# A change to a kernel

A Trainium2 kernel in raw Bass. Each change is traced through the code before it is run; then its result is given, and at the end why.

## The inputs

From the reference program:

~~~python
kernel_name = 'mk_xattn_seq_d1_seqx_r4_9cd3ae'
~~~

The reference program's inputs, by name, type and shape:

~~~text
x: float32 [8, 256, 512]
ctx_2048: float32 [8, 256, 512]
mask_BxS2_bf1: bool [8, 256]
L0_xattn_ln1_w: float32 [512]
L0_xattn_ln1_b: float32 [512]
L0_xattn_q_w: float32 [512, 512]
L0_xattn_q_b: float32 [512]
L0_xattn_k_w: float32 [512, 512]
L0_xattn_k_b: float32 [512]
L0_xattn_v_w: float32 [512, 512]
L0_xattn_v_b: float32 [512]
L0_xattn_cproj_w: float32 [512, 512]
L0_xattn_cproj_b: float32 [512]
L0_xattn_ln2_w: float32 [512]
L0_xattn_ln2_b: float32 [512]
L0_xattn_fc_w: float32 [512, 2048]
L0_xattn_fc_b: float32 [2048]
L0_xattn_proj_w: float32 [2048, 512]
L0_xattn_proj_b: float32 [512]
~~~

## The kernel

This version passes the check below. Parts that the changes do not touch are left out, as marked.

~~~python
import numpy as np
import concourse.bass as bass
from concourse import mybir
from contextlib import ExitStack
fp32 = mybir.dt.float32
fp32r = mybir.dt.float32r
bf16 = mybir.dt.bfloat16
fp16 = mybir.dt.float16
u8 = mybir.dt.uint8
ALU = mybir.AluOpType
ACT = mybir.ActivationFunctionType
AX = mybir.AxisListType
def xattn_kernel(nc, x, ctx_in, mask, ln1_w, ln1_b, q_w, q_b, k_w, k_b, v_w, v_b, c_w, c_b,
                 ln2_w, ln2_b, fc_w, fc_b, proj_w, proj_b, out):
    B, LQ, D = x.shape
    LK = ctx_in.shape[1]
    H, HD = 16, 32
    INNER = fc_w.shape[1]
    P = 128
    KT = D // P
    TT = LQ // P
    KC = LK // P
    GH = P // HD
    NG = H // GH
    GROUPS = B * NG
# ... lines 26 to 28 left out
    CHUNKS = B * LQ // CW
    VW = 1 + 3 * HD
    VW_LO = 1 + 2 * HD
    SCALE = float(HD) ** -0.5
# ... lines 33 to 40 stand in the diff
        def sb(name, shape, dt, offset):
            return nc.alloc_sbuf_tensor_at(name, shape, dt, offset=offset)
        BASE = 16512
        KB = 1024
        hidden = sb("hidden", [P, B * TT, D], fp32, BASE)
        C0 = BASE + 32 * KB
        ident = sb("ident", [P, P], fp32, C0)
        cols = sb("cols", [P, 6 * KT + FT], fp32, C0 + 512)
        maskcol = sb("maskcol", [P, B * KC], fp32, C0 + 704)
        maskcol_raw = sb("maskcol_raw", [P, B * KC], u8, C0 + 768)
        stats = sb("stats", [P, 2, 6], fp32, C0 + 800)
        mv = sb("mv", [P, 2, 2], fp32, C0 + 864)
        rstd = sb("rstd", [P, 2], fp32, C0 + 896)
        mhalf = sb("mhalf", [P, 2], fp32, C0 + 928)
        vareps = sb("vareps", [P, 2], fp32, C0 + 960)
        maskbias = sb("maskbias", [P, KC], fp32, C0 + 992)
        scratch = sb("scratch", [P, 1], fp32, C0 + 1024)
        act_scratch = sb("act_scratch", [P, 1], fp32, C0 + 672)
        R0 = C0 + 1056
        w_att = sb("w_att", [P, 4, 2, KT, D], fp32r, R0)
        w_att_raw = sb("w_att_raw", [P, 4, 2, KT, D], fp32, R0)
        A1 = R0 + 64 * KB
        stacks = sb("stacks", [P, H, 2, LQ], fp32r, A1)
        qst, kst = stacks[:, :, 0], stacks[:, :, 1]
        A2 = A1 + 32 * KB
        att_t = sb("att_t", [P, 2, KT, LQ], fp32r, A2)
        p32 = sb("p32", [P, 2, 2 * LQ], fp32, A2 + 8 * KB)
        p_hi = sb("p_hi", [P, 8, 2 * LQ], fp16, A2 + 12 * KB)
        p_lo = sb("p_lo", [P, 8, 2 * LQ], fp16, A2 + 20 * KB)
        vparts = sb("vparts", [P, KC, H, VW], bf16, A2 + 28 * KB)
        A3 = R0 + 131 * KB
        xs = sb("xs", [P, 2, KT, LQ], fp32r, A3)
        cs = sb("cs", [P, 2, KT, LK], fp32r, A3 + 8 * KB)
        ctx_sb = sb("ctx_sb", [P, KC, D], fp32, A3 + 16 * KB)
        xn = sb("xn", [P, 2, TT, D // 2], fp32, A3 + 20 * KB)
        x_t = sb("x_t", [P, KT, LQ], fp32, A3 + 20 * KB)
        qk = sb("qk", [P, 4, LQ], fp32r, A3 + 24 * KB)
# ... lines 78 to 90 stand in the diff
        w_mlp = [sb(f"w_mlp{i}", [P, 4, D], fp32r, R0 + 8 * KB * i) for i in range(FT)]
        w_mlp_raw = [sb(f"w_mlp_raw{i}", [P, 4, D], fp32, R0 + 8 * KB * i) for i in range(FT)]
        y_hi = sb("y_hi", [P, KT, CW], fp32r, A3)
        y_lo = sb("y_lo", [P, KT, CW], fp32r, A3 + 8 * KB)
        yn = sb("yn", [P, 2, D], fp32, A3 + 16 * KB)
        y_t = sb("y_t", [P, KT, CW], fp32, A3 + 20 * KB)
        h32 = sb("h32", [P, 2, CW], fp32, A3 + 28 * KB)
        h_hi = sb("h_hi", [P, 2, CW], fp32r, A3 + 32 * KB)
# ... lines 99 to 105 stand in the diff
        ST, MX, PV, MS = 0, 2, 4, 6
        QLO, KHI, QHI, KLO = range(4)
        HIGH, LOW = (QHI, KHI), (QLO, KLO)
        ACC, FC, TR = (0, 1, 6, 7), 2, 4
        def turned(c, t):
            return psum[:, (FC if isinstance(c, int) and c == 0 else TR) + t % 2, :]
        names = """x_loaded ctx_loaded ln1_loaded qkb_loaded small_loaded mlp_columns_loaded mask_stored out_stored
# ... lines 113 to 119 stand in the diff
            w2_hi w2_lo fc_mm proj_mm y_tr y_affine y_normed y_hi_done y_lo_done h_done h_hi_done h_lo_done
            pb_loaded pb_added out_added y_stats y_mv y_var y_rstd""".split()
        s = {n: ctx.enter_context(nc.semaphore(n)) for n in names}
        wqk_loaded = [ctx.enter_context(nc.semaphore(f"wqk_loaded{c}")) for c in range(NG)]
        w2_loaded = [ctx.enter_context(nc.semaphore(f"w2_loaded{i}")) for i in range(FT)]
        stack_filled = [s["stack_filled0"], s["stack_filled1"]]
        SMALL = 2 * 16
        FILLS = (4 + 1) * 16
        def wait(eng, sem, value):
            if not isinstance(value, int) or value > 0:
                eng.wait_ge(s[sem] if isinstance(sem, str) else sem, value)
        def batch(b):
            return not isinstance(b, int) or 0 <= b < B
        def group(G):
            return not isinstance(G, int) or 0 <= G < GROUPS
        USES = [("qk", 0), ("ctx", 0), ("ctx", 1), ("m", 0), ("c", 1),
                ("qk", 1), ("m", 1), ("att", 0), ("att", 1), ("v", 0),
                ("qk", 2), ("m", 2), ("v", 1),
                ("qk", 3), ("m", 3), ("c", 0), ("x", 0), ("x", 1)]
        def emptied(it, kind, n):
            if kind in ("qk", "m"):
# ... lines 141 to 147 stand in the diff
            return {"v": ("v_added", b * 2 + (n + 1)), "att": ("att_lo_done", b * 2 + (n + 1)),
                    "c": ("hidden_added", b * 2 + (n + 1)), "x": (("x_affine_act", "x_affine_dve")[n], b * 2 + 2),
                    "ctx": ("ctx_lo_done", b * 2 + (n + 1))}[kind]
        def bank_of(it, kind, n):
            k = USES.index((kind, n))
# ... lines 153 to 158 left out
        def in_bank(kind, n):
            return psum[:, MS + USES.index((kind, n)) % 2, :]
# ... lines 161 to 199 left out
        def _(sp):
            def address_follows():
                sp.wait_ge(s["pool_consts"], 1)
            def load_x(b):
                if not isinstance(b, int) or b > 0:
                    wait(sp, "x_loaded", b * 16)
# ... lines 206 to 208 left out
            def load_ctx(b):
                if not isinstance(b, int) or b > 0:
                    wait(sp, "ctx_tr", b * 2)
                    address_follows()
                sp.dma_start(ctx_sb[:, :, :], x_rows(ctx_in, b)).then_inc(s["ctx_loaded"], 16)
# ... lines 214 to 216 left out
            def load_small(dst, src, sem):
                with nc.allow_non_contiguous_dma(reason="per-partition vectors, a few KB"):
                    sp.dma_start(dst, src).then_inc(s[sem], 16)
# ... lines 220 to 226 left out
            load_small(cols[:, LN1W:LN1W + KT], column(ln1_w), "ln1_loaded")
            load_small(cols[:, LN1B:LN1B + KT], column(ln1_b), "ln1_loaded")
            load_ctx(0)
            load_qk_piece(0)
            load_small(mrow_raw[:, :], mask, "maskrow_loaded")
            load_small(cols[:, QB:QB + KT], column(q_b), "qkb_loaded")
            load_small(cols[:, KB_:KB_ + KT], column(k_b), "qkb_loaded")
            sp.dma_start(w_att_raw[:, 2, 1, :, :], v_w.rearrange("(k p) n -> p k n", p=P)).then_inc(s["wv_loaded"], 16)
            for c in range(1, NG):
                load_qk_piece(c)
            load_small(maskcol_raw[:, :], mask.rearrange("b (c p) -> p (b c)", p=P), "maskcol_loaded")
            sp.dma_start(w_att_raw[:, 3, 1, :, :], c_w.rearrange("(k p) n -> p k n", p=P)).then_inc(s["wc_loaded"], 16)
# ... lines 239 to 246 stand in the diff
                if g == 0 and batch(it + 2) and not (isinstance(it, int) and it == -1):
                    load_x(it + 2)
                if g == 1 and batch(it + 2):
                    load_ctx(it + 2)
                if group(G):
                    scratch_rows = qk_rows[(g + 3) % 2]
                    filled = stack_filled[(g + 3) % 2]
                    wait(sp, filled, fills_upto(G - 2, (g + 3) % 2))
                    address_follows()
                    wait(sp, "qk_lo_done", (G + 1) * 2)
                    sp.dma_start(scratch_rows, qk[:, :, :].bitcast(fp32).rearrange("p n q -> p (n q)")).then_inc(s["qk_stored"], 16)
# ... lines 258 to 271 stand in the diff
                    for r, first in ((1, QHI), (2, QLO)):
                        sp.dma_start(stacks[HD * r:HD * r + HD, slot, :, :].rearrange("d h n q -> d h (n q)").bitcast(fp32),
                                     by_dim[:, :, first * LQ:(first + 2) * LQ]).then_inc(filled, 16)
                    for n, part in enumerate((QHI, KHI)):
                        sp.dma_start(stacks[0:HD, slot, n, :].bitcast(fp32),
                                     by_dim[:, :, part * LQ:(part + 1) * LQ]).then_inc(filled, 16)
            def load_tile(i):
                sp.dma_start(w_mlp_raw[i][:, 1, :].rearrange("p (k f) -> p k f", k=KT),
                             fc_w[:, i * P:(i + 1) * P].rearrange("(k p) f -> p k f", p=P)).then_inc(w2_loaded[i], 16)
                sp.dma_start(w_mlp_raw[i][:, 3, :], proj_w[i * P:(i + 1) * P, :]).then_inc(w2_loaded[i], 16)
            def tail(it, g):
                if it == B - 1 and g == 0:
                    wait(sp, "qk_proj", GROUPS)
                    wait(sp, "v_proj", B * 2)
# ... lines 286 to 289 left out
            wait(sp, "c_proj", B * 2)
            sp.dma_start(pb_bc[:, :], proj_b.rearrange("(o n) -> o n", o=1).to_broadcast([P, D])).then_inc(s["pb_loaded"], 16)
            for i in range(6, FT):
                load_tile(i)
            def store(c, first):
                for t in range(CH):
                    wait(sp, "out_added", c * CH + (t + 1))
# ... lines 297 to 299 left out
                    sp.dma_start(rows, src).then_inc(s["out_stored"], 16)
# ... lines 301 to 304 left out
            sp.wait_ge(s["out_stored"], 16 * B * TT)
        @block.gpsimd
        def _(pool):
# ... lines 308 to 312 left out
            def repeated(v):
                return v.rearrange("(o n) -> o n", o=1).to_broadcast([P, D])
            pool.memset(ident[:, :], 0.0).then_inc(s["ident_zero"], 1)
            pool.wait_ge(s["ident_zero"], 1)
            pool.affine_select(out=ident[:, :], in_=ident[:, :], compare_op=ALU.not_equal, fill=1.0,
# ... lines 318 to 329 stand in the diff
            def constants():
                small(vb_bc[:, :], repeated(v_b), "small_loaded")
                small(cb_bc[:, :], repeated(c_b), "small_loaded")
# ... lines 333 to 336 left out
            def split_weight_lo(n):
                pool.wait_ge(s["w_hi_act"], n - 1)
                pool.tensor_tensor(w_att[:, n, 1, :, :], w_att_raw[:, n, 1, :, :], w_att[:, n, 0, :, :].bitcast(fp32),
                                   ALU.subtract).then_inc(s["w_lo_pool"], 1)
            def step(it, g):
                G = it * NG + g
                for u in range(4):
                    if u == 2 and g == 2 and batch(it + 2):
                        inverse_std(it + 2, TT, "ln_var", "ln_rstd")
                    if u == 2 and g == 0 and batch(it - 1):
                        b = it - 1
                        wait(pool, "pv_taken", (b + 1) * 16)
                        for t in range(TT):
                            a = att[:, t, :].rearrange("p (h d) -> p h d", h=H)
                            pool.tensor_tensor(a, a, rl[:, t, :].rearrange("p (h o) -> p h o", o=1).to_broadcast([P, H, HD]),
                                               ALU.mult).then_inc(s["att_normed"], 1)
                    if group(G):
                        wait(pool, "p_hi_done", (G * 4) + (u + 1))
                        wait(pool, "pv_mm", (G - 1) * 2)
                        slot = (g % 2) * 4 + u
                        pool.tensor_tensor(p_lo[:, slot, :], p32[:, u % 2, :], p_hi[:, slot, :],
                                           ALU.subtract).then_inc(s["p_lo_done"], 1)
                if g == 1 and batch(it + 1):
                    b = it + 1
                    wait(pool, "x_normed", (b + 1) * 2)
                    wait(pool, "small_loaded", SMALL)
                    for t in range(TT):
                        h = hidden_tile(b * TT + t)
                        pool.tensor_tensor(h, h, cb_bc[:, :], ALU.add).then_inc(s["cb_added"], 1)
# ... lines 366 to 373 left out
            def pb(j):
                wait(pool, "y_normed", j + 1)
                h = hidden_tile(j)
                pool.tensor_tensor(h, h, pb_bc[:, :], ALU.add).then_inc(s["pb_added"], 1)
# ... lines 378 to 387 left out
        def _(act):
            act.wait_ge(s["ident_ready"], 1)
            act.activation(act_scratch[:, :], ident[:, 0:1], ACT.Exp)
            def qk_weights_hi(c):
                act.wait_ge(wqk_loaded[c], 32)
                for n in range(2):
                    act.activation(w_att[:, n, 0, :, c * P:(c + 1) * P], w_att_raw[:, n, 1, :, c * P:(c + 1) * P],
                                   ACT.Copy).then_inc(s["w_hi_qk"], 1)
            def weights_hi(n, sem):
                act.wait_ge(s[sem], 16)
                act.activation(w_att[:, n, 0, :, :], w_att_raw[:, n, 1, :, :], ACT.Copy).then_inc(s["w_hi_act"], 1)
            qk_weights_hi(0)
            def weights():
                weights_hi(2, "wv_loaded")
                for c in range(1, NG):
                    qk_weights_hi(c)
                act.wait_ge(s["qkb_loaded"], 32)
            def exps(it, g, u):
                G = it * NG + g
                if not group(G):
                    return
                kc = u % KC
                n = G * 4 + u
                wait(act, "st_mm", n + 1)
                wait(act, "p_lo_done", n - 1)
                act.activation(p32[:, u % 2, :], psum[:, ST + kc, :], ACT.Exp, bias=maskbias[:, kc:kc + 1], scale=SCALE32)
                wait(act, "pv_mm", (G - 1) * 2)
                act.activation(p_hi[:, (g % 2) * 4 + u, :], psum[:, ST + kc, :], ACT.Exp, bias=maskbias[:, kc:kc + 1],
                               scale=SCALE32).then_inc(s["p_hi_done"], 1)
            def context_hi(it, j):
                b = it + 1
                wait(act, "ctx_tr", b * 2 + (j + 1))
# ... lines 420 to 426 stand in the diff
                act.activation(v1[:, :, :], v32[:, :, :], ACT.Copy).then_inc(s["v1_cast"], 1)
            def values_cast(b, part):
                wait(act, "v_rest", b + 1)
                wait(act, "pv_mm", b * 8)
                lo = 1 + HD * part
                act.activation(vparts[:, :, :, lo:lo + HD], (v32 if part else v1)[:, :, :].rearrange("p c (h d) -> p c h d", h=H),
                               ACT.Copy).then_inc(s["v_cast"], 1)
            def qk_high(it, g):
                G = it * NG + g + 3
                if group(G):
                    wait(act, "qk_proj", G + 1)
                    wait(act, "qk_stored", G * 16)
                    for n, col in ((0, QB), (1, KB_)):
                        act.activation(qk[:, HIGH[n], :], in_bank("qk", g)[:, n * LQ:(n + 1) * LQ], ACT.Identity,
                                       bias=cols[:, col + (g + 3) % NG:col + (g + 3) % NG + 1]).then_inc(s["qk_hi_done"], 1)
            def maxima_out(it, g):
# ... lines 443 to 456 stand in the diff
                act.activation(xs[:, 0, :, :], x_t[:, :, :], ACT.Copy).then_inc(s["x_hi_done"], 1)
            def affine_x(b):
                if isinstance(b, int) and b == 0:
                    act.wait_ge(s["ln1_loaded"], 32)
                wait(act, "x_tr", b * 2 + 1)
                wait(act, "x_hi_done", b)
                wait(act, "x_lo_done", b)
                for k in range(2):
                    act.activation(x_t[:, k, :], in_bank("x", 0)[:, k * LQ:(k + 1) * LQ], ACT.Identity,
                                   scale=cols[:, LN1W + k:LN1W + k + 1],
                                   bias=cols[:, LN1B + k:LN1B + k + 1]).then_inc(s["x_affine_act"], 1)
            def mask_columns(b):
                wait(act, "p_hi_done", b * 16)
                cut = slice(b * KC, (b + 1) * KC) if isinstance(b, int) else bass.ds(b * KC, KC)
                act.activation(maskbias[:, :], maskcol[:, cut], ACT.Copy).then_inc(s["maskbias_ready"], 1)
            def step(it, g):
                if g == 0 and batch(it):
                    wait(act, "maskbias_ready", it + 1)
                qk_high(it, g)
                if isinstance(it, int) and (it, g) == (-1, 1):
                    weights_hi(3, "wc_loaded")
                    act.wait_ge(s["mask_ready"], 3)
                    mask_columns(0)
                if isinstance(it, int) and (it, g) == (-1, 0):
                    x_hi(0)
                if g == 0:
                    if batch(it + 1):
                        context_hi(it, 0)
                    exps(it, g, 0)
                    if batch(it + 1):
# ... lines 487 to 489 left out
                    if batch(it + 1) and not (isinstance(it, int) and it == -1):
                        x_hi(it + 1)
                    if batch(it):
                        values_cast(it, 1)
                if g == 1:
# ... lines 495 to 502 stand in the diff
                    maxima_out(it, g)
                if g == 3:
# ... lines 505 to 507 left out
                if g == 3 and batch(it + 2):
                    affine_x(it + 2)
                exps(it, g, 2)
                exps(it, g, 3)
                if g == 0 and batch(it):
                    values_cast(it, 0)
                if g == 2 and batch(it + 1):
                    first_part(it + 1)
                if g == 3 and batch(it + 1) and not (isinstance(it, int) and it == -1):
                    mask_columns(it + 1)
            def affine(c, j, t):
                wait(act, "y_tr", j + 1)
                wait(act, "y_lo_done", (j - t))
                for k in range(KT):
                    act.activation(y_t[:, k, t * P:(t + 1) * P], turned(c, t)[:, k * P:(k + 1) * P], ACT.Identity,
                                   scale=cols[:, LN2W + k:LN2W + k + 1],
                                   bias=cols[:, LN2B + k:LN2B + k + 1]).then_inc(s["y_affine"], 1)
            def gelu(F, f):
                wait(act, "fc_mm", F + 1)
                wait(act, "h_lo_done", F - 1)
                act.activation(h32[:, f % 2, :], psum[:, FC + f % 2, :], ACT.Gelu_apprx_tanh,
                               bias=cols[:, FCB + f:FCB + f + 1]).then_inc(s["h_done"], 1)
            def tail(it, g):
                if (it, g) == (B - 1, 2):
                    act.wait_ge(s["mlp_columns_loaded"], 3 * 16)
                    wait(act, "x_lo_done", B)
# ... lines 534 to 537 left out
                if it == B and g == 1:
                    wait(act, "v_split", B)
# ... lines 540 to 552 left out
        def _(dve):
            def qk_weights_lo(c):
                for n in range(2):
                    dve.wait_ge(s["w_hi_qk"], 2 * c + n + 1)
                    piece = w_att[:, n, :, :, c * P:(c + 1) * P]
                    dve.tensor_tensor(piece[:, 1], w_att_raw[:, n, 1, :, c * P:(c + 1) * P], piece[:, 0].bitcast(fp32),
                                      ALU.subtract).then_inc(s["w_lo_dve"], 1)
            def first_weights_lo():
                qk_weights_lo(0)
                dve.wait_ge(s["maskrow_loaded"], 16)
                dve.tensor_scalar(maskrow[:, 1, :], mrow_raw[:, :], MASKED, -MASKED, ALU.mult, ALU.add).then_inc(s["mask_ready"], 1)
            def weights_lo():
                dve.wait_ge(s["w_hi_act"], 1)
                dve.tensor_tensor(w_att[:, 2, 1, :, :], w_att_raw[:, 2, 1, :, :], w_att[:, 2, 0, :, :].bitcast(fp32),
                                  ALU.subtract).then_inc(s["w_lo_v"], 1)
                for c in range(1, NG):
                    qk_weights_lo(c)
            def mask_columns():
                dve.wait_ge(s["small_loaded"], SMALL)
                dve.wait_ge(s["maskcol_loaded"], 16)
                dve.tensor_scalar(maskcol[:, :], maskcol_raw[:, :], SCALE32 * MASKED, -SCALE32 * MASKED,
                                  ALU.mult, ALU.add).then_inc(s["mask_ready"], 1)
                dve.wait_ge(s["mask_ready"], 2)
                dve.tensor_scalar_add(maskcol[:, :], maskcol[:, :], PSHIFT).then_inc(s["mask_ready"], 1)
            def maximum(it, g, heads):
                G = it * NG + g + 2
# ... lines 579 to 596 stand in the diff
                for t, j in enumerate(tiles):
                    dve.bn_stats(stats[:, t, :], hidden_tile(j)).then_inc(s[stats_sem], 1)
                wait(dve, stats_sem, (b + 1) * n)
# ... lines 600 to 604 left out
            def add_hidden(it, t):
# ... lines 606 to 609 left out
                dve.tensor_tensor(h, in_bank("c", t), h, ALU.add).then_inc(s["hidden_added"], 1)
            def add_values(it, t):
# ... lines 612 to 614 left out
                dve.tensor_tensor(v32[:, t, :], in_bank("v", t), vb_bc[:, :], ALU.add).then_inc(s["v_added"], 1)
            def low_parts(it, g):
                G = it * NG + g + 3
                if group(G):
                    wait(dve, "qk_hi_done", (G + 1) * 2)
                    for n, col in ((0, QB), (1, KB_)):
                        piece = slice(n * LQ, (n + 1) * LQ)
                        dve.scalar_tensor_tensor(out=qk[:, LOW[n], :], in0=in_bank("qk", g)[:, piece],
                                                 scalar=cols[:, col + (g + 3) % NG:col + (g + 3) % NG + 1],
                                                 in1=qk[:, HIGH[n], :].bitcast(fp32), op0=ALU.add,
                                                 op1=ALU.subtract).then_inc(s["qk_lo_done"], 1)
            v_heads = v32[:, :, :].rearrange("p c (h d) -> p c h d", h=H)
            def affine_x(b):
# ... lines 628 to 632 left out
                for k in range(2):
                    dve.tensor_scalar(x_t[:, 2 + k, :], in_bank("x", 1)[:, k * LQ:(k + 1) * LQ],
                                      cols[:, LN1W + 2 + k:LN1W + 3 + k], cols[:, LN1B + 2 + k:LN1B + 3 + k],
                                      ALU.mult, ALU.add).then_inc(s["x_affine_dve"], 1)
            def x_lo(b):
                wait(dve, "x_hi_done", b + 1)
                dve.tensor_tensor(xs[:, 1, :, :], x_t[:, :, :], xs[:, 0, :, :].bitcast(fp32),
                                  ALU.subtract).then_inc(s["x_lo_done"], 1)
            def context_lo(it, j):
                b = it + 1
# ... lines 643 to 654 stand in the diff
                    h0 = GH * ((g - 1) % NG)
                    dve.tensor_reduce(out=att[:, t, h0 * HD:(h0 + GH) * HD].rearrange("p (h d) -> p h d", h=GH),
                                      in_=rows[:, :, 1:VW].rearrange("p h (s d) -> p h d s", s=3),
                                      axis=AX.X, op=ALU.add).then_inc(s["pv_taken"], 1)
                    dve.reciprocal(rl[:, t, h0:h0 + GH], rows[:, :, 0]).then_inc(s["pv_taken"], 1)
            def step(it, g):
                low_parts(it, g)
                if isinstance(it, int) and (it, g) == (-1, 1):
                    mask_columns()
                if isinstance(it, int) and (it, g) == (-1, 0):
                    x_lo(0)
                if g == 0 and batch(it + 1):
                    context_lo(it, 0)
                    context_lo(it, 1)
                if g == 3 and batch(it + 2):
# ... lines 670 to 674 left out
                    for t in range(TT):
                        dve.tensor_scalar(xn[:, :, t, :], hidden_tile(b * TT + t).rearrange("p (j d) -> p j d", j=2), mv[:, t, 0:1], rstd[:, t:t + 1],
                                          ALU.subtract, ALU.mult).then_inc(s["x_normed"], 1)
                if isinstance(it, int) and (it, g) == (B - 1, 3):
# ... lines 679 to 685 stand in the diff
                    wait(dve, "v_cast", it * 2 + 1)
                    for kc in range(KC):
                        ins = dve.tensor_tensor(vparts[:, kc, :, 1 + 2 * HD:VW], v_heads[:, kc],
# ... lines 689 to 701 stand in the diff
                    wait(dve, "ln_rstd", b)
                    wait(dve, "x_normed", b * 2)
                    statistics(b, [b * TT + t for t in range(TT)], "ln_stats", "ln_mv", "ln_var")
                if g in (1, 2) and batch(it + 1):
                    add_values(it, g - 1)
                last = isinstance(it, int) and (it, g) == (B - 1, 0)
# ... lines 708 to 720 left out
                if g == 3 and batch(it + 1):
                    wait(dve, "v1_cast", it + 2)
                    dve.tensor_tensor(v32[:, :, :], v32[:, :, :], v1[:, :, :], ALU.subtract).then_inc(s["v_rest"], 1)
            def weights(i):
# ... lines 725 to 727 left out
                dve.tensor_tensor(w_mlp[i][:, 1::2, :], w_mlp_raw[i][:, 1::2, :], w_mlp[i][:, 0::2, :].bitcast(fp32),
                                  ALU.subtract).then_inc(s["w2_lo"], 1)
# ... lines 730 to 733 left out
            def ln2_norm(j, t):
                wait(dve, "y_rstd", j + 1)
                wait(dve, "y_tr", j - 1)
                dve.tensor_scalar(yn[:, t % 2, :], hidden_tile(j), mv[:, 0, 0:1], rstd[:, 0:1],
                                  ALU.subtract, ALU.mult).then_inc(s["y_normed"], 1)
            def split_y(c):
                wait(dve, "y_affine", (c + 1) * CH * KT)
                wait(dve, "fc_mm", c * FT)
                for k in range(KT):
                    dve.tensor_copy(y_hi[:, k, :], y_t[:, k, :]).then_inc(s["y_hi_done"], 1)
                    wait(dve, "y_hi_done", c * KT + (k + 1))
                    dve.tensor_tensor(y_lo[:, k, :], y_t[:, k, :], y_hi[:, k, :].bitcast(fp32),
                                      ALU.subtract).then_inc(s["y_lo_done"], 1)
# ... lines 747 to 753 left out
            def tail(it, g):
# ... lines 755 to 766 left out
                if (it, g) == (B, 1):
                    weights(2)
                    wait(dve, "att_tr", B * 2)
# ... lines 770 to 772 left out
            def add_out(c):
                for t in range(CH):
# ... lines 775 to 777 left out
                    dve.tensor_tensor(h, psum[:, ACC[t], :], h, ALU.add).then_inc(s["out_added"], 1)
            wait(dve, "hidden_added", B * 2)
# ... lines 780 to 798 left out
        def _(pe):
            def three_passes(out_ap, pairs):
                n = len(pairs)
                for i, (a_hi, a_lo, b_hi, b_lo) in enumerate(pairs):
                    nc.tensor.matmul(out_ap, a_hi, b_hi, start=(i == 0), stop=False)
                    nc.tensor.matmul(out_ap, a_hi, b_lo, start=False, stop=False)
                    ins = nc.tensor.matmul(out_ap, a_lo, b_hi, start=False, stop=(i == n - 1))
                return ins
            pe.wait_ge(s["ident_ready"], 1)
            def transposed_scores(it, g, pair):
                G = it * NG + g
# ... lines 810 to 816 stand in the diff
                    for hh in range(2):
                        h = GH * g + 2 * pair + hh
                        ins = nc.tensor.matmul(psum[:, ST + kc, hh * LQ:(hh + 1) * LQ],
                                               kst[0:SUBROWS, h, kc * P:(kc + 1) * P], qst[0:SUBROWS, h, :],
                                               start=True, stop=True)
                    ins.then_inc(s["st_mm"], 1)
            def scores(it, g, heads):
                G = it * NG + g + 2
                if not group(G):
# ... lines 826 to 832 stand in the diff
                    for t in range(TT):
                        ins = nc.tensor.matmul(psum[:, MX + hh % 2, t * LK:(t + 1) * LK],
                                               qst[0:MAXROWS, h, t * P:(t + 1) * P], kst[0:MAXROWS, h, :],
                                               start=True, stop=True)
                    ins.then_inc(s["max_mm"], 1)
            def project_qk(it, g):
                G = it * NG + g + 3
# ... lines 840 to 844 left out
                if isinstance(it, int) and it == -1:
                    pe.wait_ge(s["w_lo_dve"], 2 * G + 2)
                elif isinstance(it, int) and it == 0 and g == 0:
                    pe.wait_ge(s["w_lo_dve"], 2 * NG)
                bank = bank_of(it, "qk", g)
                c0 = P * ((g + 3) % NG)
                for n, src in ((0, xs), (1, cs)):
                    ins = three_passes(bank[:, n * LQ:(n + 1) * LQ],
                                       [(w_att[:, n, 0, k, c0:c0 + P], w_att[:, n, 1, k, c0:c0 + P],
                                         src[:, 0, k, :], src[:, 1, k, :]) for k in range(KT)])
                ins.then_inc(s["qk_proj"], 1)
            def project_v(it, t):
                if not batch(it + 1):
                    return
                wait(pe, "w_lo_v", 1)
                bank = bank_of(it, "v", t)
                three_passes(bank, [(cs[:, 0, k, t * P:(t + 1) * P], cs[:, 1, k, t * P:(t + 1) * P],
                                     w_att[:, 2, 0, k, :], w_att[:, 2, 1, k, :]) for k in range(KT)]).then_inc(s["v_proj"], 1)
            def project_c(it, t):
# ... lines 864 to 866 left out
                wait(pe, "att_lo_done", (b + 1) * 2)
                wait(pe, "w_lo_pool", 1)
                bank = bank_of(it, "c", t)
                three_passes(bank, [(att_t[:, 0, k, t * P:(t + 1) * P], att_t[:, 1, k, t * P:(t + 1) * P],
                                     w_att[:, 3, 0, k, :], w_att[:, 3, 1, k, :]) for k in range(KT)]).then_inc(s["c_proj"], 1)
            def transposes(it, kind, j, b, src, ready, per_batch, done):
                if not batch(b):
                    return
                wait(pe, ready, (b + 1) * per_batch)
                bank = bank_of(it, kind, j)
                for i in range(2):
                    for t in range(TT):
                        k = 2 * j + i
                        ins = nc.tensor.transpose(bank[:, i * LQ + t * P:i * LQ + (t + 1) * P],
                                                  src[:, j, t, i * P:(i + 1) * P] if kind == "x" else src[:, t, k * P:(k + 1) * P],
                                                  ident[:, :])
                ins.then_inc(s[done], 1)
            def values(it, g):
# ... lines 885 to 888 left out
                wait(pe, "p_lo_done", (G + 1) * 4)
# ... lines 890 to 892 left out
                for t in range(TT):
                    wait(pe, "pv_taken", (G - 1) * 4 + (2 * t + 2))
                    for hh in range(GH):
                        o = psum[:, PV + t, hh * VW:(hh + 1) * VW]
                        for kc in range(KC):
                            slot = (gp % 2) * 4 + (hh // 2) * 2 + kc
                            cut = slice((hh % 2) * LQ + t * P, (hh % 2) * LQ + (t + 1) * P)
                            nc.tensor.matmul(o, p_hi[:, slot, cut], vparts[:, kc, GH * gp + hh, :],
                                             start=(kc == 0), stop=False)
                            ins = nc.tensor.matmul(o[:, 0:VW_LO], p_lo[:, slot, cut], vparts[:, kc, GH * gp + hh, 0:VW_LO],
                                                   start=False, stop=(kc == KC - 1))
                    ins.then_inc(s["pv_mm"], 1)
            def transpose_max(it, g):
# ... lines 906 to 915 stand in the diff
                    values(it, g)
                    project_c(it, 1)
                    fc(0, 0, 0)
                    return
                last = isinstance(it, int) and it == B - 1
# ... lines 921 to 929 left out
                        transposed_scores(it, g, 1)
                        scores(it, g, (2, 3))
                    project_c(it, 1)
# ... lines 933 to 941 stand in the diff
                if g == 2:
                    transpose_max(it, g)
                    values(it, g)
# ... lines 945 to 958 left out
                if last and g == 2:
                    wait(pe, "max_taken", GROUPS * 4)
# ... lines 961 to 966 left out
            def fc(c, F, f):
                wait(pe, "w2_lo", f + 1)
                wait(pe, "h_done", F - 1)
                for k in range(KT):
                    wait(pe, "y_lo_done", c * KT + (k + 1))
                    w = w_mlp[f][:, :, k * P:(k + 1) * P]
                    bank = psum[:, FC + f % 2, :]
                    nc.tensor.matmul(bank, w[:, 0, :], y_hi[:, k, :], start=(k == 0), stop=False)
                    nc.tensor.matmul(bank, w[:, 0, :], y_lo[:, k, :], start=False, stop=False)
                    ins = nc.tensor.matmul(bank, w[:, 1, :], y_hi[:, k, :], start=False, stop=(k == KT - 1))
                ins.then_inc(s["fc_mm"], 1)
            def proj(c, F, f):
                wait(pe, "h_lo_done", F + 1)
                if isinstance(F, int) and F == 0:
                    wait(pe, "p_hi_done", GROUPS * 4)
                    wait(pe, "hidden_added", B * 2)
                for t in range(CH):
                    if f == 0:
                        wait(pe, "out_added", (c - 1) * CH + (t + 1))
                    cut = slice(t * P, (t + 1) * P)
# ... lines 987 to 991 left out
            def transpose_y(c, j, t):
                wait(pe, "y_normed", j + 1)
                wait(pe, "y_affine", (j - 1) * KT)
                for k in range(KT):
                    ins = nc.tensor.transpose(turned(c, t)[:, k * P:(k + 1) * P], yn[:, t % 2, k * P:(k + 1) * P], ident[:, :])
# ... lines 997 to 1033 left out
~~~

## The check

Each version is built for the chip and then run in the instruction-level simulator with its race detector on. The run must end, and the outputs must be finite and agree with the reference within bounds. A version can fail by a data race, a semaphore race, a deadlock, NaN or inf, wrong values, a read of memory that it has not written, or a refusal by the build. The simulator fills memory that was never written with NaN and refuses most reads of bytes that still belong to an earlier tile.

## Change 1, to the kernel above

~~~diff
--- before.py
+++ after.py
@@ -33,8 +33,8 @@
     EPS = 1e-5
     PSHIFT = 7.5
     MASKED = float(2.0 ** 127)
-    MAXROWS = 3 * HD + 1
-    SUBROWS = 3 * HD + 3
+    MAXROWS = 3 * HD + 3
+    SUBROWS = 3 * HD + 2
     SCALE32 = float(np.float32(SCALE))
     ctx = ExitStack()
     with ctx:
@@ -78,13 +78,13 @@
         v32 = sb("v32", [P, KC, D], fp32, A3 + 28 * KB)
         A4 = A3 + 32 * KB
         att = sb("att", [P, TT, D], fp32, A4)
+        fixed_rows = sb("fixed_rows", [B, 2, 2, LK], fp32, A4)
         vb_bc = sb("vb_bc", [P, D], fp32, A4 + 4 * KB)
         cb_bc = sb("cb_bc", [P, D], fp32, A4 + 6 * KB)
         A5 = A4 + 8 * KB
-        negm = sb("negm", [P, TT, GH], fp32, A5)
-        m12 = sb("m12", [P, TT, 3 * GH], fp32r, A5 + 32)
+        negm = [sb(f"negm{i}", [P, TT, GH], fp32, A5 + 32 * i) for i in range(2)]
         rl = sb("rl", [P, TT, H], fp32, A5 + 160)
-        mrow = sb("mrow", [3 * GH, LQ], fp32r, A5 + 288)
+        mrow = sb("mrow", [HD + GH, LQ], fp32r, A5 + 288)
         mrow_raw = sb("maskrow_raw", [B, LK], u8, A5 + 288 + KB)
         v1 = sb("v1", [P, KC, D], bf16, A5 + 544 + KB)
         maskrow = sb("maskrow", [B, 2, LK], fp32, A5 + 544 + KB)
@@ -99,7 +99,7 @@
         h_lo = sb("h_lo", [P, 2, CW], fp32r, A3 + 36 * KB)
         pb_bc = sb("pb_bc", [P, D], fp32, A3 + 40 * KB)
         assert A3 + 42 * KB <= 229344 and A5 + 544 + 3 * KB <= 229344
-        mask_rows = nc.dram_tensor("mask_rows", [B, 2, LK], fp32, kind="Internal").ap()
+        mask_rows = nc.dram_tensor("mask_rows", [B, 3, 2, LK], fp32, kind="Internal").ap()
         qk_rows = nc.dram_tensor("qk_rows", [2, P, 4 * LQ], fp32, kind="Internal").ap()
         LN1W, LN1B, QB, KB_, LN2W, LN2B, FCB = [KT * i for i in range(7)]
         psum = ctx.enter_context(nc.psum_tensor("psum", [P, 8, 512], fp32))
@@ -113,7 +113,7 @@
             ident_zero ident_ready pool_consts mask_ready maskbias_ready
             maskrow_loaded maskcol_loaded wv_loaded wc_loaded w_hi_qk w_hi_act w_lo_dve w_lo_v w_lo_pool
             qk_proj x_tr ctx_tr max_mm st_mm pv_mm m_tr att_tr v_proj c_proj
-            x_affine_act x_affine_dve qk_hi_done qk_lo_done p_hi_done p_lo_done mrow_ready att_hi_done att_lo_done
+            x_affine_act x_affine_dve qk_hi_done qk_lo_done p_hi_done p_lo_done att_hi_done att_lo_done
             v1_cast v_cast v_rest v_split v_added max_taken m_hi_done m_lo_done pv_taken att_normed hidden_added
             ln_stats ln_mv ln_var ln_rstd x_normed cb_added x_hi_done x_lo_done ctx_hi_done ctx_lo_done
             qk_stored stack_filled0 stack_filled1 m_stored
@@ -141,7 +141,7 @@
                 G = it * NG + n + (3 if kind == "qk" else 1)
                 if not group(G):
                     return None
-                return ("qk_lo_done", (G + 1) * 2) if kind == "qk" else ("mrow_ready", G + 1)
+                return ("qk_lo_done", (G + 1) * 2) if kind == "qk" else ("m_lo_done", G + 1)
             b = it + {"v": 1, "att": -1, "c": -1 - n, "x": 2, "ctx": 1}[kind]
             if not batch(b):
                 return None
@@ -239,8 +239,9 @@
             load_x(1)
             sp.wait_ge(s["mask_ready"], 1)
             sp.wait_ge(s["pool_consts"], 5)
-            sp.dma_start(mask_rows, maskrow[:, :, :]).then_inc(s["mask_stored"], 16)
-            sp.wait_ge(s["mask_stored"], 16)
+            sp.dma_start(mask_rows[:, 2], maskrow[:, :, :]).then_inc(s["mask_stored"], 16)
+            sp.dma_start(mask_rows[:, 0:2], fixed_rows[:, :, :, :]).then_inc(s["mask_stored"], 16)
+            sp.wait_ge(s["mask_stored"], 32)
             def step(it, g):
                 G = it * NG + g + 3
                 b = it if g == 0 else it + 1
@@ -258,14 +259,17 @@
                 if group(G - 2):
                     slot = slice(GH * ((g + 1) % NG), GH * ((g + 1) % NG) + GH)
                     address_follows()
-                    wait(sp, "mrow_ready", G - 1)
-                    sp.dma_start(qst[3 * HD:3 * HD + 3, slot, :].bitcast(fp32),
-                                 mrow[:, :].bitcast(fp32)).then_inc(s["m_stored"], 16)
+                    wait(sp, "m_hi_done", G - 1)
+                    sp.dma_start(qst[3 * HD:3 * HD + 1, slot, :].bitcast(fp32),
+                                 mrow[0:GH, :].bitcast(fp32)).then_inc(s["m_stored"], 16)
+                    wait(sp, "m_lo_done", G - 1)
+                    sp.dma_start(qst[3 * HD + 1:3 * HD + 2, slot, :].bitcast(fp32),
+                                 mrow[HD:HD + GH, :].bitcast(fp32)).then_inc(s["m_stored"], 16)
                 if group(G):
                     slot = slice(GH * ((g + 3) % NG), GH * ((g + 3) % NG) + GH)
                     row = mask_rows[b:b + 1] if isinstance(b, int) else mask_rows[bass.ds(b, 1)]
-                    sp.dma_start(stacks[3 * HD:3 * HD + 1, slot, :, :].bitcast(fp32),
-                                 row.rearrange("b (o n) q -> b o n q", o=1).to_broadcast([1, GH, 2, LK])).then_inc(filled, 16)
+                    sp.dma_start(stacks[3 * HD:3 * HD + 3, slot, :, :].rearrange("r h n q -> r h (n q)").bitcast(fp32),
+                                 row.rearrange("b r (o n) q -> (b r) o (n q)", o=1).to_broadcast([3, GH, 2 * LK])).then_inc(filled, 16)
                     address_follows()
                     wait(sp, "qk_stored", (G + 1) * 16)
                     by_dim = scratch_rows.rearrange("(h d) f -> d h f", h=GH)
@@ -318,12 +322,10 @@
                                base=0, pattern=[[-1, P]], channel_multiplier=1).then_inc(s["ident_ready"], 1)
             pool.memset(mhalf[:, :], -0.5).then_inc(s["pool_consts"], 1)
             pool.wait_ge(s["pool_consts"], 1)
-            pool.memset(m12[:, :, :].bitcast(fp32), 0.0).then_inc(s["pool_consts"], 1)
             pool.memset(vparts[:, :, :, 0:1], 1.0).then_inc(s["pool_consts"], 1)
             pool.memset(maskrow[:, 0, :], 1.0).then_inc(s["pool_consts"], 1)
-            pool.wait_ge(s["pool_consts"], 4)
-            pool.memset(kst[3 * HD:3 * HD + 3, :, :].bitcast(fp32), 1.0).then_inc(s["pool_consts"], 1)
-            pool.wait_ge(s["pool_consts"], 5)
+            pool.memset(fixed_rows[:, :, 0, :], 0.0).then_inc(s["pool_consts"], 1)
+            pool.memset(fixed_rows[:, :, 1, :], 1.0).then_inc(s["pool_consts"], 1)
             def inverse_std(b, n, var_sem, out_sem):
                 wait(pool, var_sem, b + 1)
                 pool.tensor_tensor(rstd[:, 0:n], vareps[:, 0:n], mhalf[:, 0:n], ALU.pow).then_inc(s[out_sem], 1)
@@ -420,7 +422,7 @@
                 act.activation(cs[:, 0, 2 * j:2 * j + 2, :], in_bank("ctx", j).rearrange("p (k q) -> p k q", k=2),
                                ACT.Copy).then_inc(s["ctx_hi_done"], 1)
             def first_part(b):
-                wait(act, "mask_stored", 16)
+                wait(act, "mask_stored", 32)
                 wait(act, "v_rest", b)
                 wait(act, "v_cast", b * 2)
                 wait(act, "v_added", (b + 1) * 2)
@@ -443,14 +445,13 @@
                 G = it * NG + g + 1
                 if group(G):
                     wait(act, "m_tr", G + 1)
-                    wait(act, "m_stored", G * 16)
-                    act.activation(mrow[:, :], in_bank("m", g)[0:3 * GH, 0:LQ], ACT.Copy).then_inc(s["mrow_ready"], 1)
-            def attention_hi(b):
+                    wait(act, "m_stored", G * 32)
+                    act.activation(mrow[0:GH, :], in_bank("m", g)[0:GH, 0:LQ], ACT.Copy).then_inc(s["m_hi_done"], 1)
+            def attention_hi(b, j):
                 wait(act, "c_proj", b * 2)
-                for j in range(2):
-                    wait(act, "att_tr", b * 2 + (j + 1))
-                    act.activation(att_t[:, 0, 2 * j:2 * j + 2, :], in_bank("att", j).rearrange("p (k q) -> p k q", k=2),
-                                   ACT.Copy).then_inc(s["att_hi_done"], 1)
+                wait(act, "att_tr", b * 2 + (j + 1))
+                act.activation(att_t[:, 0, 2 * j:2 * j + 2, :], in_bank("att", j).rearrange("p (k q) -> p k q", k=2),
+                               ACT.Copy).then_inc(s["att_hi_done"], 1)
             def x_hi(b):
                 wait(act, "x_affine_act", (b + 1) * 2)
                 wait(act, "x_affine_dve", (b + 1) * 2)
@@ -495,8 +496,10 @@
                     exps(it, g, 0)
                     maxima_out(it, g)
                     if batch(it - 1):
-                        attention_hi(it - 1)
+                        attention_hi(it - 1, 0)
                     exps(it, g, 1)
+                    if batch(it - 1):
+                        attention_hi(it - 1, 1)
                 if g == 2:
                     exps(it, g, 0)
                     exps(it, g, 1)
@@ -579,18 +582,17 @@
                 if not group(G):
                     return
                 if heads[0] == 0:
-                    wait(dve, "m_lo_done", G)
+                    wait(dve, "m_tr", G - 1)
                 for h in heads:
                     n = G * 4 + h
                     wait(dve, "max_mm", n + 1)
-                    dve.tensor_reduce(out=negm[:, :, h:h + 1], in_=psum[:, MX + h % 2, :].rearrange("p (t k) -> p t k", t=TT),
+                    dve.tensor_reduce(out=negm[g % 2][:, :, h:h + 1], in_=psum[:, MX + h % 2, :].rearrange("p (t k) -> p t k", t=TT),
                                       axis=AX.X, op=ALU.max, negate=True).then_inc(s["max_taken"], 1)
-                if heads[-1] == GH - 1:
-                    wait(dve, "max_taken", (G + 1) * 4)
-                    wait(dve, "m_tr", G)
-                    dve.tensor_copy(m12[:, :, GH:2 * GH], negm[:, :, :]).then_inc(s["m_hi_done"], 1)
+            def maxima_lo(it, g):
+                G = it * NG + g + 1
+                if group(G):
                     wait(dve, "m_hi_done", G + 1)
-                    dve.tensor_tensor(m12[:, :, 2 * GH:3 * GH], negm[:, :, :], m12[:, :, GH:2 * GH].bitcast(fp32),
+                    dve.tensor_tensor(mrow[HD:HD + GH, :], in_bank("m", g)[0:GH, 0:LQ], mrow[0:GH, :].bitcast(fp32),
                                       ALU.subtract).then_inc(s["m_lo_done"], 1)
             def statistics(b, tiles, stats_sem, mv_sem, var_sem):
                 n = len(tiles)
@@ -643,12 +645,17 @@
                 wait(dve, "ctx_hi_done", b * 2 + (j + 1))
                 dve.tensor_tensor(cs[:, 1, 2 * j:2 * j + 2, :], in_bank("ctx", j).rearrange("p (k q) -> p k q", k=2),
                                   cs[:, 0, 2 * j:2 * j + 2, :].bitcast(fp32), ALU.subtract).then_inc(s["ctx_lo_done"], 1)
+            def attention_lo(b, j):
+                wait(dve, "att_hi_done", b * 2 + (j + 1))
+                dve.tensor_tensor(att_t[:, 1, 2 * j:2 * j + 2, :], in_bank("att", j).rearrange("p (k q) -> p k q", k=2),
+                                  att_t[:, 0, 2 * j:2 * j + 2, :].bitcast(fp32), ALU.subtract).then_inc(s["att_lo_done"], 1)
             def products_out(it, g):
                 G = it * NG + g - 1
                 if not group(G):
                     return
                 if (g - 1) % NG == 0:
                     wait(dve, "att_tr", it * 2)
+                    wait(dve, "mask_stored", 32)
                 for t in range(TT):
                     wait(dve, "pv_mm", G * 2 + (t + 1))
                     rows = psum[:, PV + t, 0:GH * VW].rearrange("p (h c) -> p h c", c=VW)
@@ -679,7 +686,11 @@
                     ln2_norm(3, 3)
                 if g != 1:
                     products_out(it, g)
+                if g == 3:
+                    maxima_lo(it, g)
                 maximum(it, g, (0, 1))
+                if g != 3:
+                    maxima_lo(it, g)
                 if g == 0 and batch(it + 1) and not (isinstance(it, int) and it == -1):
                     x_lo(it + 1)
                 if g == 0 and batch(it):
@@ -689,13 +700,11 @@
                                                 vparts[:, kc, :, 1 + HD:1 + 2 * HD], ALU.subtract)
                     ins.then_inc(s["v_split"], 1)
                 if g == 1 and batch(it - 1):
-                    b = it - 1
-                    for j in range(2):
-                        wait(dve, "att_hi_done", b * 2 + (j + 1))
-                        dve.tensor_tensor(att_t[:, 1, 2 * j:2 * j + 2, :], in_bank("att", j).rearrange("p (k q) -> p k q", k=2),
-                                          att_t[:, 0, 2 * j:2 * j + 2, :].bitcast(fp32), ALU.subtract).then_inc(s["att_lo_done"], 1)
+                    attention_lo(it - 1, 0)
                 if g == 1:
                     products_out(it, g)
+                if g == 1 and batch(it - 1):
+                    attention_lo(it - 1, 1)
                 if g == 2 and batch(it + 2):
                     b = it + 2
                     wait(dve, "x_loaded", (b + 1) * 16)
@@ -810,7 +819,7 @@
                 if not group(G):
                     return
                 if pair == 0:
-                    wait(pe, "m_stored", (G + 1) * 16)
+                    wait(pe, "m_stored", (G + 1) * 32)
                 for kc in range(KC):
                     n = G * 4 + 2 * pair + kc
                     wait(pe, "p_hi_done", n - 1)
@@ -826,7 +835,6 @@
                     return
                 if heads[0] == 0:
                     wait(pe, stack_filled[g % 2], fills_upto(G, g % 2))
-                    wait(pe, "pool_consts", 5)
                 for hh in heads:
                     h = GH * ((g + 2) % NG) + hh
                     wait(pe, "max_taken", G * 4 + (hh - 1))
@@ -906,10 +914,10 @@
                 G = it * NG + g + 1
                 if not group(G):
                     return
-                wait(pe, "m_lo_done", G + 1)
+                wait(pe, "max_taken", (G + 1) * 4)
                 bank = bank_of(it, "m", g)
                 for t in range(TT):
-                    ins = nc.tensor.transpose(bank[0:3 * GH, t * P:(t + 1) * P], m12[:, t, :].bitcast(fp32), ident[:, :])
+                    ins = nc.tensor.transpose(bank[0:GH, t * P:(t + 1) * P], negm[(g + 1) % 2][:, t, :], ident[:, :])
                 ins.then_inc(s["m_tr"], 1)
             def step(it, g):
                 if isinstance(it, int) and (it, g) == (B, 0):
@@ -933,9 +941,9 @@
                 if g == 1:
                     transpose_max(it, g)
                     scores(it, g, (0, 1))
-                    for j in range(2):
-                        transposes(it, "att", j, it - 1, att, "att_normed", 2, "att_tr")
+                    transposes(it, "att", 0, it - 1, att, "att_normed", 2, "att_tr")
                     values(it, g)
+                    transposes(it, "att", 1, it - 1, att, "att_normed", 2, "att_tr")
                     project_v(it, 0)
                     if isinstance(it, int) and it == B:
                         fc(0, 1, 1)
~~~

### Trace

1. The diff in order.
 - `MAXROWS` 97→99, `SUBROWS` 99→98.
 - New `fixed_rows` at A4, under `att`. `m12` goes, `negm` becomes two buffers, and `mrow` has 36 partitions.
 - DRAM `mask_rows` gains a row axis of 3. `mrow_ready` goes, and `emptied` for "m" uses `m_lo_done`.
 - SP: two mask stores (count 32), two m stores per group (32), and a three-row fill.
 - Pool: the memsets of `m12` and `kst` give way to two of `fixed_rows`.
 - ACT: `maxima_out` writes `mrow[0:GH]`, and `attention_hi` is split by j.
 - DVE: `maximum` loses its split, `maxima_lo` and `attention_lo` are new, and `products_out` waits `mask_stored`.
 - PE: m_stored counts of 32, the `pool_consts` wait removed, transposes of `negm`, and att 1 moved behind `values`.

2. Meaning of rows 96 to 98. `fixed_rows[:, :, 0]` = 0 and `[:, :, 1]` = 1 go to mask_rows rows 0 and 1; maskrow (1, mask) goes to row 2. The fill gives q = 0, 0, 1 and k = 1, 1, mask. `scores` over 99 rows adds 0·1 + 0·1 + 1·mask, which is the mask. The m stores then put hi in q row 96 and lo in row 97, and `transposed_scores` over 98 rows adds hi + lo and leaves the mask out. Before, q row 96 became 0 for the same effect. The values agree.

3. Fill shapes. The source is [1,3,2,LK] → [3,1,512], broadcast to [3,4,512]; the destination is `stacks[96:99, slot]` as [3,4,512]. Partitions come from dim 0. Fills per group stay at 1+2+2 = 5, matching `FILLS`. The m store has destination [1,4,256] and source [4,256], 1024 elements each; the passing code paired [3,4,256] with [12,256] in the same way, split over partitions, so head order is kept.

4. Space. Two t-halves of LK fill a 512-column bank, so LK = 256 and TT = 2. `fixed_rows` takes 2·2·256·4 = 4096 bytes, ending exactly at `vb_bc` (A4+4 KB). `negm0` and `negm1` take A5..A5+64, below `rl` at +160. `mrow` takes 1024 bytes per partition from +288 and ends at `maskrow_raw`. Nothing overlaps while live except `att`.

5. Does `att` get overwritten while `fixed_rows` is being read? The first writer is `products_out(0,1)`, G=0, where (g-1)%NG = 0, so it passes `wait(dve, "mask_stored", 32)`. Both stores come from SP and 32 is their full total. This closes. `v1` over `maskrow` is guarded by the same 32 in `first_part`.

6. `pool_consts`: mhalf 1, vparts 2, maskrow 3, fixed rows 4 and 5. SP waits 5 before either store. PE dropped its own wait; are the ones in `vparts` column 0 still ordered before `values`? SP passes 5, stores, waits 32, and then issues fills; PE waits `stack_filled` in `scores`. The chain holds. The removed `kst` memset is replaced by the fill, which writes k rows 96..98 in every slot before `scores` reads them.

7. negm buffers. `maximum` at (it,g) handles G=4it+g+2 in buffer g%2; `transpose_max` handles 4it+g+1 in buffer (g+1)%2. Group 0 is written at (-1,2) in buffer 0 and read at (-1,3) from buffer 0. Group 2 rewrites buffer 0 at (0,0) after `m_tr` ≥ 1, which means group 0 was transposed. Middle: group 5 waits `m_tr` 4, covering group 3, the last user of buffer 1. PE reads after `max_taken` (G+1)*4, all four heads. This closes.

8. mrow and counts. ACT for group G waits `m_tr` G+1 and `m_stored` G*32, then writes partitions 0..3. DVE waits `m_hi_done` G+1 and writes 32..35 from PSUM 0..3 and SBUF 0..3. It has one PSUM input and one SBUF input, and start 32 is a quadrant. SP stores each half after its own semaphore. Could increments of group G+1 meet PE's wait for (G+1)*32? Its first store needs `m_hi_done` G+2, which ACT gives only after `m_stored` reaches (G+1)*32. No mixing is possible.

9. PSUM bank of m. ACT reads, then DVE after `m_hi_done`, and the next tenant waits `m_lo_done`, which is later than both reads. Two engines never meet there.

10. Fill against old readers. At SP step g the fill is for G=4it+g+3, over slots last read by `transposed_scores` of 4it+g-1. SP has waited `m_hi_done` for group 4it+g+1, whose `transpose_max(it,g)` follows that read in PE's program order. The Trainium skill says matmuls complete in program order. Start-up groups have no old reader.

11. Deadlock in step g=1? PE: m1, scores (0,1), att 0, values, att 1, v 0. att 1 (use 8) needs m1 (use 6) emptied: `maxima_lo` follows `maximum(0,1)`, whose scores PE issued first. `products_out(it,1)` waits `att_tr` it*2, so att 1 must not depend on it. `values` there serves group 4it (the tail calls `values` at it=B, g=0, so it lags by one) and waits `pv_taken` of group 4it-1, done in `products_out(it,0)`. PE therefore reaches att 1. v 0 waits `att_lo_done` 2b+1 from `attention_lo(.,0)`, before `products_out`. ACT's second half follows `exps` u=1, needing pair 0 scores, `p_lo_done` of groups up to 4it and `pv_mm` of groups up to 4it-1. No cycle appears.

12. Other steps. At g=0, `maxima_lo` frees m0 for qk1, in the next step. At g=2 the tenant after m2 is qk3, also the next step. At g=3 the x use (16) waits m3 (14), and `maxima_lo` is put before `maximum`, so it needs no scores of that step. PE's and ACT's full orders at g=0 and g=3 are left out. SP's `m_lo_done` wait at step g needs fills only from step g-1.

13. Last trip. At (B-1,2) `maxima_lo` serves group 4B-1 and `maximum` returns; at (B-1,3) both return and `emptied` gives None. At it=B, att 0 and att 1 run with `values(B,1)` empty. `pb_bc` over negm and mrow is loaded after `c_proj` B*2, behind every m_stored wait on PE.

14. Weighing. No fault was met. The riskiest accesses are the `fixed_rows` bytes under `att`, closed by `wait(dve, "mask_stored", 32)`, and the bank of att 1, closed by `m_lo_done` after scores already issued. What remains is the left-out order at g=0 and g=3. The forecast is a pass.

Verdict before the run: it passes the check (chance of passing: 83 in 100).

### Result

The version passed the check. It also gave the right result on a Trainium2 chip.

## Why change 1 passed

A near version was refused by the build:

~~~text
AssertionError: Cannot rearrange SBTensorHandle or PSumTensorHandle across different partitions
  line 196, in xattn_kernel: @block.sync
  line 285, in _: iterations(sp, step, tail=tail)
  line 167, in iterations: step(-1, g)
  line 259, in step: mrow[:, :].bitcast(fp32).rearrange("(r h) q -> r h q", r=2)[:, 0:GH, :]).then_inc(s["m_stored"], 16)
~~~

From that version to this one (the hunks that bear on the fault; 16 others are left out):

~~~diff
--- before.py
+++ after.py
@@ -82,5 +85,5 @@
         negm = [sb(f"negm{i}", [P, TT, GH], fp32, A5 + 32 * i) for i in range(2)]
         rl = sb("rl", [P, TT, H], fp32, A5 + 160)
-        mrow = sb("mrow", [2 * HD, LQ], fp32r, A5 + 288)
+        mrow = sb("mrow", [HD + GH, LQ], fp32r, A5 + 288)
         mrow_raw = sb("maskrow_raw", [B, LK], u8, A5 + 288 + KB)
         v1 = sb("v1", [P, KC, D], bf16, A5 + 544 + KB)
@@ -255,12 +260,15 @@
                     slot = slice(GH * ((g + 1) % NG), GH * ((g + 1) % NG) + GH)
                     address_follows()
+                    wait(sp, "m_hi_done", G - 1)
+                    sp.dma_start(qst[3 * HD:3 * HD + 1, slot, :].bitcast(fp32),
+                                 mrow[0:GH, :].bitcast(fp32)).then_inc(s["m_stored"], 16)
                     wait(sp, "m_lo_done", G - 1)
-                    sp.dma_start(qst[3 * HD + 1:3 * HD + 3, slot, :].bitcast(fp32),
-                                 mrow[:, :].bitcast(fp32).rearrange("(r h) q -> r h q", r=2)[:, 0:GH, :]).then_inc(s["m_stored"], 16)
+                    sp.dma_start(qst[3 * HD + 1:3 * HD + 2, slot, :].bitcast(fp32),
+                                 mrow[HD:HD + GH, :].bitcast(fp32)).then_inc(s["m_stored"], 16)
                 if group(G):
                     slot = slice(GH * ((g + 3) % NG), GH * ((g + 3) % NG) + GH)
                     row = mask_rows[b:b + 1] if isinstance(b, int) else mask_rows[bass.ds(b, 1)]
-                    sp.dma_start(stacks[3 * HD:3 * HD + 1, slot, :, :].bitcast(fp32),
-                                 row.rearrange("b (o n) q -> b o n q", o=1).to_broadcast([1, GH, 2, LK])).then_inc(filled, 16)
+                    sp.dma_start(stacks[3 * HD:3 * HD + 3, slot, :, :].rearrange("r h n q -> r h (n q)").bitcast(fp32),
+                                 row.rearrange("b r (o n) q -> (b r) o (n q)", o=1).to_broadcast([3, GH, 2 * LK])).then_inc(filled, 16)
                     address_follows()
                     wait(sp, "qk_stored", (G + 1) * 16)
@@ -440,5 +446,5 @@
                 if group(G):
                     wait(act, "m_tr", G + 1)
-                    wait(act, "m_stored", G * 16)
+                    wait(act, "m_stored", G * 32)
                     act.activation(mrow[0:GH, :], in_bank("m", g)[0:GH, 0:LQ], ACT.Copy).then_inc(s["m_hi_done"], 1)
             def attention_hi(b, j):
@@ -797,5 +820,5 @@
                     return
                 if pair == 0:
-                    wait(pe, "m_stored", (G + 1) * 16)
+                    wait(pe, "m_stored", (G + 1) * 32)
                 for kc in range(KC):
                     n = G * 4 + 2 * pair + kc
~~~

The tightest place is the store of the two maximum rows. `maxima_lo` puts its output at a quadrant start: hi sits in `mrow[0:GH, :]` (partitions 0 to 3) and lo in `mrow[HD:HD + GH, :]` (partitions 32 to 35), 28 unused partitions apart.

The near version moved both with one DMA, whose source was `mrow[:, :]` of 64 partitions under `rearrange("(r h) q -> r h q", r=2)[:, 0:GH, :]`. That splits the partition dimension of an SBUF tensor. The builder refused exactly that expression: "Cannot rearrange SBTensorHandle or PSumTensorHandle across different partitions". The rule comes from the message; the Trainium skill's SBUF page agrees that an operand's partitions come from dim 0 alone.

Here each half is a plain partition slice with its own DMA into row 96 or row 97. The new rearrange on `stacks`, `"r h n q -> r h (n q)"`, leaves dim 0 alone, and the `(b r)` merge is on DRAM. Two stores make 32 per group, and `wait(act, "m_stored", G * 32)` and `wait(pe, "m_stored", (G + 1) * 32)` ask for the full sum. Rows 96 and 97 start as q = 0, so `MAXROWS` = 99 adds only the mask, and `SUBROWS` = 98 leaves it out.

The trace in hindsight. Step 3 decided the place where the near version broke: it took the m store's source as a plain [4,256] slice, and its remark that partitions come from dim 0, made there of the fill, holds for that slice too. Step 8 closed the counts of 32. Step 14 named `fixed_rows` under `att` and the bank of att 1 as the riskiest accesses, while the neighbouring refusal lay at the `mrow` source; `wait(dve, "mask_stored", 32)` does close the first of the two. Step 11 rested partly on unprinted lines: the group number in `values` was inferred from its tail call, and the place of `transposed_scores` pair 0 in step g=1 is not printed. Step 12 said that the full orders at g=0 and g=3 are left out. The pass settles those doubts for the simulator, and the right result on the chip agrees.

To carry over. When one DMA is to gather rows from separated partition ranges of an SBUF tensor, check that no rearrange splits its partition dimension. If it becomes one DMA per range, recount every wait on the shared semaphore.
